# A change to a kernel

A Trainium2 kernel in raw Bass. Each change is traced through the code before it is run; then its result is given, and at the end why.

## The inputs

The reference program's inputs, by name, type and shape:

~~~text
x: float32 [1024, 512]
src: int32 [16384]
dst: int32 [16384]
L0_gnn_W: float32 [512, 512]
L0_gnn_b: float32 [512]
L0_mix_W_in: float32 [512, 512]
L0_mix_b_in: float32 [512]
L0_mix_Wq: float32 [64, 32]
L0_mix_Wk: float32 [64, 32]
L0_mix_Wv: float32 [64, 64]
L0_mix_W_out: float32 [512, 512]
L0_mix_b_out: float32 [512]
L0_ffn_gate_w: float32 [512, 16]
L0_ffn_w1: float32 [16, 512, 256]
L0_ffn_b1: float32 [16, 256]
L0_ffn_w2: float32 [16, 256, 512]
L0_ffn_b2: float32 [16, 512]
L0_ffn_sw1: float32 [512, 256]
L0_ffn_sb1: float32 [256]
L0_ffn_sw2: float32 [256, 512]
L0_ffn_sb2: float32 [512]
L1_gnn_wc: float32 [512, 512]
L1_gnn_wn: float32 [512, 512]
L1_gnn_bias: float32 [512]
L1_mix_w_qkv: float32 [512, 1536]
L1_mix_w_proj: float32 [512, 512]
L1_mix_b_proj: float32 [512]
L1_ffn_Wg: float32 [512, 64]
L1_ffn_bg: float32 [64]
L1_ffn_W1: float32 [64, 512, 256]
L1_ffn_b1: float32 [64, 256]
L1_ffn_W2: float32 [64, 256, 512]
L1_ffn_b2: float32 [64, 512]
L1_ffn_gamma: float32 [512]
L1_ffn_beta: float32 [512]
~~~

## The kernel

This version passes the check below. Parts that the changes do not touch are left out, as marked.

~~~python
from contextlib import ExitStack
import concourse.bass as bass
from concourse import mybir
ALU = mybir.AluOpType
ACT = mybir.ActivationFunctionType
AX_X = mybir.AxisListType.X
F32 = mybir.dt.float32
F16 = mybir.dt.float16
BF16 = mybir.dt.bfloat16
I32 = mybir.dt.int32
U32 = mybir.dt.uint32
RMAX = bass.bass_isa.ReduceOp.max
ds = bass.ds
P = 128
N = 1024
D = 512
NE = 16384
T = N // P
K = D // P
HEADS = 8
DH = D // HEADS
SLICE = 32
GRP = 4 * P
NG = NE // GRP
HID = 256
HJ = HID // P
E0 = 16
CAP = N // E0
E1 = 64
C = 64
U = 4
MAXT = E1 + (2 * N - E1) // C + U
MAXT -= MAXT % U
EPS = 1e-5
def build(nc, A, out):
    with ExitStack() as ctx:
        def sb(name, shape, dt=F32):
            return ctx.enter_context(nc.sbuf_tensor(name, shape, dt))
# ... lines 39 to 47 left out
        def S(name):
            name = name[:-1] if name[:-1] in adds else name
            if name not in sems:
                sems[name] = ctx.enter_context(nc.semaphore(name))
            return sems[name]
        def count(name, n):
            return S(name), n + (adds[name[:-1]] * int(name[-1]) if name[:-1] in adds else 0)
        tok0_d = nc.dram_tensor("tok0_scratch", (N, D), F32).ap()
        acc0_d = nc.dram_tensor("acc0_scratch", (N, D), F32).ap()
        slot_d = nc.dram_tensor("slot_scratch", (MAXT * C, D), F32).ap()
        X = sb("X", [P, T, D])
        XN = sb("XN", [P, T, D])
        XT = sb("XT", [P, K, N])
        H = sb("H", [P, T, D])
        CT = sb("CT", [P, T, N])
        AT = sb("AT", [P, T, N])
        B1 = sb("B1", [P, 4096])
        W = sb("W", [P, 4, K, D])
        BC = sb("BC", [P, 5, D])
        BG = sb("BG", [P, E1])
        ident = sb("ident", [P, P])
        onescol = sb("onescol", [P, 1])
        ones_b = sb("ones_b", [P, P], BF16)
        tri_b = sb("tri_b", [P, P], BF16)
        zero_b = sb("zero_b", [P, D], BF16)
        zero_f = sb("zero_f", [P, D])
        iota_h = sb("iota_h", [P, N], F16)
        iota_e = sb("iota_e", [P, E1])
        pcol_i = sb("pcol_i", [P, 1], I32)
        pcol = sb("pcol", [P, 1])
        epsc = sb("epsc", [P, 1])
        edge_c = sb("edge_c", [P, 2, P])
        gmm = sb("gmm", [NG, 2])
        gov = sb("gov", [NG, 5, T])
        gval = sb("gval", [NG, 2 * T])
        gred = sb("gred", [NG, 2 * T])
        grow = sb("grow", [1, 6, T])
        grow_i = sb("grow_i", [1, 4, T], I32)
        cols_sm = sb("cols_sm", [P, 256])
        BDQ = sb("BDQ", [P, 2 * SLICE])
        BDK = sb("BDK", [P, 2 * SLICE])
        BDV = sb("BDV", [P, 2 * DH])
        GW = sb("GW", [P, K, E0 + E1])
        B2R0 = sb("B2R0", [E0, D])
        st = sb("st", [P, T, 6])
        mv = sb("mv", [P, T, 2])
        sd = sb("sd", [P, T])
        rs = sb("rs", [P, T])
        deg = sb("deg", [P, 2 * T])
        dinv = sb("dinv", [P, T])
        rcnt = sb("rcnt", [P, T])
        kmax = sb("kmax", [P, K])
        ksum = sb("ksum", [P, K])
        krec = sb("krec", [P, K])
        qm = sb("qm", [P, T, HEADS])
        qs = sb("qs", [P, T, HEADS])
        qr = sb("qr", [P, T, HEADS])
        KV = sb("KV", [P, D])
        PR = sb("PR", [P, T, E1])
        pm = sb("pm", [P, T])
        psm = sb("psm", [P, T])
        pr_ = sb("pr_", [P, T])
        sc0 = sb("sc0", [E0, CAP])
        ix0 = sb("ix0", [E0, CAP], U32)
        ixf0 = sb("ixf0", [E0, CAP])
        scT = sb("scT", [CAP, 2 * E0])
        ic0 = sb("ic0", [CAP, E0], I32)
        icur = sb("icur", [CAP, U], I32)
        top8 = sb("top8", [P, T, 8])
        ti8 = sb("ti8", [P, T, 8], U32)
# ... lines 118 to 123 left out
        PS = ctx.enter_context(nc.psum_tensor("PS", [P, 8, 512], F32))
# ... lines 125 to 132 left out
        Hf = H[:, :, :].rearrange("p a b -> p (a b)")
        onehot_s = B1[:, 0:2048].bitcast(BF16).rearrange("p (j n) -> p j n", j=4)
        onehot_d = B1[:, 2048:2304].bitcast(BF16).rearrange("p (j n) -> p j n", j=4)
        XM = ATf[:, 0:4096].rearrange("p (c n) -> p c n", c=K)
        V = ATf[:, 4096:8192].rearrange("p (t n) -> p t n", t=T)
        Q = B1[:, :].rearrange("p (t n) -> p t n", t=T)
        OT = B1[:, :].rearrange("p (c n) -> p c n", c=K)
        KTr = XN[:, :, :].rearrange("p a b -> p (a b)").rearrange("p (c n) -> p c n", c=K)
        QT = KTr
        KR = H
        SHT = B1[:, 0:2048].rearrange("p (j n) -> p j n", j=HJ)
        PT = B1[0:E0, 2048:3072]
        PTW = B1[0:E0, 3072:4096]
        O1 = CTf[:, 0:512].rearrange("p (t e) -> p t e", t=T)
        O2 = CTf[:, 512:1024].rearrange("p (t e) -> p t e", t=T)
        MB = CTf[:, 1024:1280].bitcast(BF16).rearrange("p (t e) -> p t e", t=T)
        SWW = CTf[:, 1280:1792].rearrange("p (t e) -> p t e", t=T)
        SL = CTf[:, 1792:2304].rearrange("p (t e) -> p t e", t=T)
        SLT = CTf[:, 2304:2816].rearrange("p (t e) -> p t e", t=T)
        SWT = CTf[0:E1, 2816:3840]
# ... lines 153 to 155 left out
        EW = [ATf[:, u * 2048:(u + 1) * 2048] for u in range(U)]
        EW1 = [w[:, 0:1024].rearrange("p (k n) -> p k n", k=K) for w in EW]
        EW2 = [w[:, 1024:2048].rearrange("p (j n) -> p j n", j=HJ) for w in EW]
        def expert_space(f, n):
            g = [f[0:n, u * D:(u + 1) * D] for u in range(U)]
            at = U * D
            gt = [f[:, at + b * K * n:at + (b + 1) * K * n].rearrange("p (k n) -> p k n", k=K) for b in range(2)]
            at += 2 * K * n
            ht = [f[:, at + b * HJ * n:at + (b + 1) * HJ * n].rearrange("p (j n) -> p j n", j=HJ) for b in range(2)]
            return g, gt, ht
        G0, GT0, HT0 = expert_space(Hf, CAP)
        Y0 = [Hf[0:CAP, 2816 + b * D:2816 + (b + 1) * D] for b in range(2)]
        G1, GT1, HT1 = expert_space(Hf, C)
        Y1 = [B1[0:C, u * D:(u + 1) * D] for u in range(U)]
        YG = [CTf[:, 4096 + b * D:4096 + (b + 1) * D] for b in range(4)]
        ZR = CTf[:, 0:4096].rearrange("p (t n) -> p t n", t=T)
# ... lines 172 to 174 left out
        def _(sp):
# ... lines 176 to 189 left out
            sp.dma_start(cols_sm[:, 192:196], A["L0_mix_b_in"].rearrange("(c p) -> p c", p=P),
                         allow_slow_non_contiguous=True).then_inc(S("bias_in"), 16)
            sp.dma_start(cols_sm[:, 196:198], A["L0_ffn_sb1"].rearrange("(c p) -> p c", p=P),
                         allow_slow_non_contiguous=True).then_inc(S("bias_in"), 16)
            sp.wait_ge(*count("bd_zero", 3))
            for h in range(2):
# ... lines 196 to 221 left out
            def load0(i, u):
                e = U * i + u
                sp.dma_start(EW1[u], A["L0_ffn_w1"][ds(e, 1)].rearrange("a (k p) n -> p (a k) n", p=P)
                             ).then_inc(S(f"ew0_in{u}"), 16)
                sp.dma_start(EW2[u], A["L0_ffn_w2"][ds(e, 1)].rearrange("a (k p) n -> p (a k) n", p=P)
                             ).then_inc(S(f"ew0_in{u}"), 16)
            for u in range(U):
# ... lines 229 to 247 left out
            sp.wait_ge(*count("table_ready", 2))
            turns = sp.value_load(trow_i[0:1, P:P + 1], min_val=3, max_val=MAXT // U)
            def load1(i, u):
                e = sp.value_load(trow_i[0:1, ds(U * i + u, 1)], min_val=0, max_val=E1 - 1)
                sp.dma_start(EW1[u], A["L1_ffn_W1"][ds(e, 1)].rearrange("a (k p) n -> p (a k) n", p=P)
                             ).then_inc(S(f"ew1_in{u}"), 16)
                sp.dma_start(EW2[u], A["L1_ffn_W2"][ds(e, 1)].rearrange("a (k p) n -> p (a k) n", p=P)
                             ).then_inc(S(f"ew1_in{u}"), 16)
                sp.dma_start(G1[u], slot_d[ds((U * i + u) * C, C), :]).then_inc(S(f"ew1_in{u}"), 16)
            def store1(i, u):
                sp.wait_ge(*count("ey_done1", U * i + u + 1))
                sp.dma_start(slot_d[ds((U * i + u) * C, C), :], Y1[u]).then_inc(S(f"y1_out{u}"), 16)
            sp.wait_ge(*count("mix_ready1", T))
            sp.wait_ge(*count("dispatched", 16 * 2 * T))
# ... lines 262 to 276 left out
        def _(pool):
# ... lines 278 to 296 left out
            def gather0(i, u):
                e = U * i + u
                pool.tensor_copy(icur[:, u:u + 1], ic0[:, ds(e, 1)]).then_inc(S("icur_set"), 1)
                pool.wait_ge(*count("icur_set", e + 1))
                pool.sem_inc(S("pool_passed"))
                pool.indirect_dma_start(G0[u], None, tok0_d, bass.IndirectOffsetOnAxis(ap=icur[:, u:u + 1], axis=0)
                                        ).then_inc(S(f"g0_in{u}"), 16)
            def scatter0(i, u):
                e = U * i + u
                pool.wait_ge(*count("ey_done0", e + 1))
                pool.sem_inc(S("pool_passed"))
                pool.indirect_dma_start(acc0_d, bass.IndirectOffsetOnAxis(ap=icur[:, u:u + 1], axis=0), Y0[u % 2], None,
                                        compute_op=ALU.add).then_inc(S("scattered0"), 16)
                pool.wait_ge(*count("scattered0", 16 * (e + 1)))
# ... lines 311 to 324 left out
            for t in range(T):
                for c in range(2):
                    pool.indirect_dma_start(slot_d, bass.IndirectOffsetOnAxis(ap=slot_i[:, c, t:t + 1], axis=0),
                                            XN[:, t, :], None).then_inc(S("dispatched"), 16)
            turns = pool.value_load(trow_i[0:1, P:P + 1], min_val=3, max_val=MAXT // U)
            for u in range(U):
                pool.wait_ge(*count(f"y1_out{u}", 16 * turns))
            pool.sem_inc(S("pool_passed"))
            for t in range(T):
# ... lines 334 to 341 left out
        def _(act):
            def norm_root(n):
                act.wait_ge(*count(f"var_ready{n}", 1))
                act.activation(sd[:, :], mv[:, :, 1], ACT.Sqrt, bias=epsc[:, 0:1]).then_inc(S(f"sd_ready{n}"), 1)
            def evict_xT(n):
                for i in range(2 * K):
                    act.wait_ge(*count(f"xT_ready{n}", i + 1))
                    act.activation(XT[:, i % K, (i // K) * 512:(i // K + 1) * 512], PS[:, i % 4, :], ACT.Copy
                                   ).then_inc(S(f"xT_done{n}"), 1)
# ... lines 351 to 367 left out
            def exp_q(L):
                for t in range(T):
                    w = HEADS * (SLICE if L == 0 else DH)
                    act.wait_ge(*count(f"q_shifted{L}", t + 1))
                    act.activation(Q[:, t, 0:w], Q[:, t, 0:w], ACT.Exp).then_inc(S(f"q_exp{L}"), 1)
            def evict_v(L):
                for m in range(T):
                    act.wait_ge(*count(f"v_ready{L}", m + 1))
                    act.activation(V[:, m, :], PS[:, 4 + m % 4, :], ACT.Copy).then_inc(S(f"v_done{L}"), 1)
            def exp_k(L, g):
                act.wait_ge(*count(f"kmax_ready{L}", g + 1))
                act.activation(KTr[:, g, :], KTr[:, g, :], ACT.Exp, bias=kmax[:, g:g + 1],
                               accum_out=ksum[:, g:g + 1]).then_inc(S(f"k_exp{L}"), 1)
            def evict_kr(L):
                w = HEADS * (SLICE if L == 0 else DH)
                per = 512 // w
                for i in range(T // per):
                    act.wait_ge(*count(f"kr_ready{L}", i + 1))
                    for j in range(per):
                        ins = act.activation(KR[:, i * per + j, 0:w], PS[:, i % 4, j * w:(j + 1) * w], ACT.Copy)
                    ins.then_inc(S(f"kr_done{L}"), 1)
            def evict_qT(L):
                for i in range(2 * (2 if L == 0 else K)):
                    act.wait_ge(*count(f"qT_ready{L}", i + 1))
                    act.activation(QT[:, i // 2, (i % 2) * 512:(i % 2 + 1) * 512], PS[:, 4 + i % 4, :], ACT.Copy
                                   ).then_inc(S(f"qT_done{L}"), 1)
            def evict_oT(L):
                for i in range(2 * K):
                    act.wait_ge(*count(f"oT_ready{L}", i + 1))
                    act.activation(OT[:, i // 2, (i % 2) * 512:(i % 2 + 1) * 512], PS[:, 4 + i % 4, :], ACT.Copy
                                   ).then_inc(S(f"oT_done{L}"), 1)
            def softmax_exp(n):
                act.wait_ge(*count(f"logit_shifted{n}", 1))
                w = (E0, E1)[n]
                act.activation(PR[:, :, 0:w], PR[:, :, 0:w], ACT.Exp).then_inc(S(f"logit_exp{n}"), 1)
# ... lines 403 to 422 left out
            for i in range(2 * HJ):
                act.wait_ge(*count("sh_ready", i + 1))
                act.activation(SHT[:, i // 2, (i % 2) * 512:(i % 2 + 1) * 512], PS[:, 4 + i % 4, :],
                               ACT.Gelu_apprx_tanh, bias=cols_sm[:, 196 + i // 2:197 + i // 2]
                               ).then_inc(S("sh_done"), 1)
            def expert(L, i, u, first):
                e = U * i + u
                n, gt, ht = (CAP, GT0, HT0) if L == 0 else (C, GT1, HT1)
                b = u % 2
                act.wait_ge(*count(f"eT_ready{L}", e + 1))
                if not (first and u < 2):
                    act.wait_ge(*count(f"eh_ready{L}", e - 1))
                act.activation(gt[b].rearrange("p k n -> p (k n)"), PS[:, b, 0:K * n], ACT.Copy
                               ).then_inc(S(f"eT_done{L}"), 1)
                act.wait_ge(*count(f"eh_ready{L}", e + 1))
                if not (first and u < 2):
                    act.wait_ge(*count(f"ey_ready{L}", e - 1))
                if L == 1:
                    x = act.value_load(trow_i[0:1, ds(e, 1)], min_val=0, max_val=E1 - 1)
                    bias = [cols_sm[:, ds(x + (32 + j * E1), 1)] for j in range(HJ)]
                else:
                    bias = [cols_sm[:, ds(e + j * E0, 1)] for j in range(HJ)]
                for j in range(HJ):
                    ins = act.activation(ht[b][:, j, :], PS[:, 2 + b, j * n:(j + 1) * n],
                                         ACT.Gelu_apprx_tanh if L == 0 else ACT.Relu, bias=bias[j])
                ins.then_inc(S(f"eh_done{L}"), 1)
            for u in range(U):
                expert(0, 0, u, True)
            with act.Fori(1, E0 // U) as i:
                for u in range(U):
                    expert(0, i, u, False)
            norm_root(2)
            evict_xT(2)
# ... lines 456 to 473 left out
            act.wait_ge(*count("table_ready", 2))
            turns = act.value_load(trow_i[0:1, P:P + 1], min_val=3, max_val=MAXT // U)
            for u in range(U):
                expert(1, 0, u, True)
            with act.Fori(1, turns) as i:
                for u in range(U):
                    expert(1, i, u, False)
            norm_root(4)
        @block.tensor
        def _(pe):
            def tr(bank, c0, in_, w=P):
                rows = in_.shape[0]
                return pe.transpose(PS[0:w, bank, c0:c0 + rows], in_, ident[0:rows, 0:rows])
            def transposes(n):
                for i in range(2 * K):
                    half, k = i // K, i % K
                    pe.wait_ge(*count(f"xn_ready{n}", 4 * (half + 1)))
                    if i >= 4:
                        pe.wait_ge(*count(f"xT_done{n}", i - 3))
                    for j in range(4):
                        ins = tr(i % 4, j * P, XN[:, 4 * half + j, k * P:(k + 1) * P])
                    ins.then_inc(S(f"xT_ready{n}"), 1)
            def token_rows(name, base, pairs, done, width=D):
                for m in range(T):
                    if m >= 4:
                        pe.wait_ge(*count(done, m - 3))
                    for n, (left, right) in enumerate(pairs):
                        ins = pe.matmul(PS[:, base + m % 4, 0:width], left[:, m * P:(m + 1) * P], right,
                                        start=(n == 0), stop=(n == len(pairs) - 1))
                    ins.then_inc(S(name), 1)
            pe.wait_ge(*count("consts", 7))
            pe.wait_ge(*count("edge_f_ready", 2))
            pe.wait_ge(*count("small_in", 32))
            tr(0, 0, edge_f[:, 0, :])
            tr(0, P, edge_f[:, 1, :]).then_inc(S("small_ready"), 1)
            for j in range(HJ):
                tr(1, j * E0, rows_sm[0:E0, 0, j * P:(j + 1) * P])
                ins = tr(1, 32 + j * E1, rows_sm[0:E1, 1, j * P:(j + 1) * P])
            ins.then_inc(S("small_ready"), 1)
            pe.wait_ge(*count("gnnw_in", 16))
            for k in range(K):
                for j in range(K):
                    ins = tr(4 + k, j * P, W[:, 0, j, k * P:(k + 1) * P])
                ins.then_inc(S("wT_ready"), 1)
            pe.wait_ge(*count("small_done", 2))
            transposes(0)
            pe.nop().then_inc(S("onehot_free"), 4)
            pe.wait_ge(*count("xT_done0", 2 * K))
            pe.wait_ge(*count("zeros_ready", 2))
            pe.wait_ge(*count("grow_ready", 1))
            for m in range(T):
                if m >= 2:
                    pe.wait_ge(*count("ct_done", 2 * (m - 1)))
                banks = [PS[:, 2 * (m % 2) + h, :] for h in range(2)]
                for h in range(2):
                    pe.matmul(banks[h], zero_b[:, 0:P], zero_b[:, :], start=True, stop=False)
                groups = pe.value_load(grow_i[0:1, 1, m:m + 1], min_val=1, max_val=NG)
                before = pe.value_load(grow_i[0:1, 2, m:m + 1], min_val=0, max_val=NG * m)
                with pe.Fori(0, groups) as i:
                    for j in range(4):
                        pe.wait_ge(*count("onehot_ready", (before + i) * 4 + (j + 1)))
                        pe.matmul(banks[0], onehot_d[:, j, :], onehot_s[:, j, 0:512], start=False, stop=False)
                        pe.matmul(banks[1], onehot_d[:, j, :], onehot_s[:, j, 512:1024], start=False, stop=False
                                  ).then_inc(S("onehot_free"), 1)
                pe.matmul(banks[0], zero_b[:, 0:P], zero_b[:, :], start=False, stop=True)
                pe.matmul(banks[1], zero_b[:, 0:P], zero_b[:, :], start=False, stop=True).then_inc(S("ct_ready"), 1)
            pe.wait_ge(*count("ct_done", 2 * T))
            pe.wait_ge(*count("at_done", T))
            for side, mat in ((0, AT), (1, CT)):
                for m in range(T):
                    for k in range(T):
                        ins = pe.matmul(PS[:, 4 + side, m:m + 1], mat[:, k, m * P:(m + 1) * P], onescol[:, :],
                                        start=(k == 0), stop=(k == T - 1))
            ins.then_inc(S("deg_ready"), 1)
            pe.wait_ge(*count("wT_done", K))
            token_rows("h_ready0", 0, [(XT[:, k], W[:, 3, k, :]) for k in range(K)], "h_done0")
            pe.wait_ge(*count("h_scaled", T))
            pe.wait_ge(*count("deg_done", 1))
            token_rows("gnn_ready0", 4, [(AT[:, k], H[:, k, :]) for k in range(T)], "gnn_done0")
            pe.wait_ge(*count("win_in", 16))
            for i in range(2 * K):
                if i < 4:
                    pe.wait_ge(*count("gnn_done0", T))
                else:
                    pe.wait_ge(*count("xm_done", i - 3))
                for k in range(K):
                    ins = pe.matmul(PS[:, 4 + i % 4, :], W[:, 1, k, (i // 2) * P:(i // 2 + 1) * P],
                                    XT[:, k, (i % 2) * 512:(i % 2 + 1) * 512], start=(k == 0), stop=(k == K - 1))
# ... lines 562 to 564 left out
            for i in range(4):
                g, half = i // 2, i % 2
                for s in range(2):
                    ins = pe.matmul(PS[s * 64:(s + 1) * 64, i % 4, :], BDK[:, :],
                                    XM[:, 2 * g + s, half * 512:(half + 1) * 512], start=True, stop=True,
                                    skip_group_check=True)
                ins.then_inc(S("k_ready0"), 1)
            for m in range(T):
                if m >= 4:
                    pe.wait_ge(*count("v_done0", m - 3))
                for c in range(K):
                    ins = pe.matmul(PS[:, 4 + m % 4, c * P:(c + 1) * P], XM[:, c, m * P:(m + 1) * P], BDV[:, :],
                                    start=True, stop=True, skip_group_check=True)
                ins.then_inc(S("v_ready0"), 1)
            for m in range(T):
# ... lines 580 to 583 left out
                for c in range(K):
                    ins = pe.matmul(PS[:, m % 4, c * 64:(c + 1) * 64], XM[:, c, m * P:(m + 1) * P], BDQ[:, :],
                                    start=True, stop=True, skip_group_check=True)
                ins.then_inc(S("q_ready0"), 1)
            def attend(L):
                groups = 2 if L == 0 else K
                w = groups * P
                per = 512 // w
# ... lines 592 to 618 left out
                for i in range(2 * K):
                    c, half = i // 2, i % 2
                    if i >= 4:
                        pe.wait_ge(*count(f"oT_done{L}", i - 3))
                    g, at = (c // 2, (c % 2) * P) if L == 0 else (c, 0)
                    pe.matmul(PS[:, 4 + i % 4, :], KV[:, g * vw + at:g * vw + at + P], QT[:, g, half * 512:(half + 1) * 512],
                              start=True, stop=True).then_inc(S(f"oT_ready{L}"), 1)
                pe.wait_ge(*count(f"oT_done{L}", 2 * K))
            attend(0)
# ... lines 628 to 633 left out
            for m in range(T):
                for k in range(K):
                    ins = pe.matmul(PS[:, 0, m * E0:(m + 1) * E0], XT[:, k, m * P:(m + 1) * P], GW[:, k, 0:E0],
                                    start=(k == 0), stop=(k == K - 1), skip_group_check=True)
            ins.then_inc(S("logit_ready0"), 1)
            pe.wait_ge(*count("shared_in", 32))
# ... lines 640 to 655 left out
                    ins = pe.matmul(PS[:, 4 + m % 4, :], SHT[:, j, m * P:(m + 1) * P], W[:, 0, 2 + j, :],
                                    start=(j == 0), stop=(j == HJ - 1))
                ins.then_inc(S("shared_ready"), 1)
            pe.wait_ge(*count("top_ready", 2))
            tr(0, 0, ixf0[:, :], CAP)
            tr(0, E0, sc0[:, :], CAP).then_inc(S("scT_ready"), 1)
            pe.wait_ge(*count("shared_done", T))
            for m in range(T):
                if m >= 4:
                    pe.wait_ge(*count("rb_done0", m - 3))
                pe.matmul(PS[:, 4 + m % 4, :], PTW[:, m * P:(m + 1) * P], B2R0[:, :], start=True, stop=True
                          ).then_inc(S("rb_ready0"), 1)
            pe.wait_ge(*count("rb_done0", T))
            pe.wait_ge(*count("scT_done", 1))
            def expert_T(L, e, u, i):
                n, g = (CAP, G0) if L == 0 else (C, G1)
                if L == 0:
                    pe.wait_ge(*count(f"g0_in{u}", (i + 1) * 16))
                else:
                    pe.wait_ge(*count(f"ew1_in{u}", (i + 1) * 48))
                pe.sem_inc(S("pe_passed"))
                for k in range(K):
                    ins = tr(u % 2, k * n, g[u][:, k * P:(k + 1) * P])
                ins.then_inc(S(f"eT_ready{L}"), 1)
            def expert(L, i, u, first=False, last=False):
                e = U * i + u
                n, gt, ht = (CAP, GT0, HT0) if L == 0 else (C, GT1, HT1)
                b = u % 2
                pe.wait_ge(*count(f"eT_done{L}", e + 1))
                if L == 0:
                    pe.wait_ge(*count(f"ew0_in{u}", (i + 1) * 32))
                for j in range(HJ):
                    for k in range(K):
                        ins = pe.matmul(PS[:, 2 + b, j * n:(j + 1) * n], EW1[u][:, k, j * P:(j + 1) * P], gt[b][:, k, :],
                                        start=(k == 0), stop=(k == K - 1), skip_group_check=True)
                ins.then_inc(S(f"eh_ready{L}"), 1)
                if not last:
                    if u < U - 1:
                        expert_T(L, e + 1, u + 1, i)
                    else:
                        expert_T(L, e + 1, 0, i + 1)
                pe.wait_ge(*count(f"eh_done{L}", e + 1))
                if not (first and u < 2):
                    pe.wait_ge(*count(f"ey_done{L}", e - 1))
                for j in range(HJ):
                    ins = pe.matmul(PS[0:n, 4 + b, :], ht[b][:, j, :], EW2[u][:, j, :],
                                    start=(j == 0), stop=(j == HJ - 1))
                ins.then_inc(S(f"ey_ready{L}"), 1)
            expert_T(0, 0, 0, 0)
            for u in range(U):
                expert(0, 0, u, first=True)
            with pe.Fori(1, E0 // U - 1) as i:
                for u in range(U):
                    expert(0, i, u)
            for u in range(U):
                expert(0, E0 // U - 1, u, last=(u == U - 1))
            transposes(2)
            pe.wait_ge(*count("ey_done0", E0))
            pe.wait_ge(*count("xT_done2", 2 * K))
            pe.wait_ge(*count("wn_in", 16))
            token_rows("h_ready1", 4, [(XT[:, k], W[:, 3, k, :]) for k in range(K)], "h_done1")
            pe.wait_ge(*count("wk_in", 16))
            for i in range(2 * K):
                c, half = i // 2, i % 2
                if i >= 4:
                    pe.wait_ge(*count("k_done1", i - 3))
                for k in range(K):
                    ins = pe.matmul(PS[:, i % 4, :], W[:, 0, k, c * P:(c + 1) * P],
                                    XT[:, k, half * 512:(half + 1) * 512], start=(k == 0), stop=(k == K - 1))
                ins.then_inc(S("k_ready1"), 1)
            pe.wait_ge(*count("h_done1", T))
            pe.wait_ge(*count("wv_in", 16))
            token_rows("v_ready1", 4, [(XT[:, k], W[:, 2, k, :]) for k in range(K)], "v_done1")
            pe.wait_ge(*count("k_done1", 2 * K))
            pe.wait_ge(*count("wq_in", 16))
            token_rows("q_ready1", 0, [(XT[:, k], W[:, 1, k, :]) for k in range(K)], "q_done1")
            pe.wait_ge(*count("v_done1", T))
            token_rows("gnn_ready1", 4, [(CT[:, k], H[:, k, :]) for k in range(T)], "gnn_done1")
            pe.wait_ge(*count("gnn_done1", T))
            attend(1)
# ... lines 736 to 742 left out
            for m in range(T):
                for k in range(K):
                    ins = pe.matmul(PS[:, 0, m * E1:(m + 1) * E1], XT[:, k, m * P:(m + 1) * P], GW[:, k, E0:],
                                    start=(k == 0), stop=(k == K - 1), skip_group_check=True)
            ins.then_inc(S("logit_ready1"), 1)
            pe.wait_ge(*count("mb_ready", 1))
            for m in range(T):
                for q in range(m + 1):
                    pe.matmul(PS[:, 1, m * E1:(m + 1) * E1], tri_b[:, :] if q == m else ones_b[:, :], MB[:, q, :],
                              start=(q == 0), stop=(q == m), skip_group_check=True)
            for q in range(T):
                ins = pe.matmul(PS[:, 2, 0:E1], ones_b[:, :], MB[:, q, :], start=(q == 0), stop=(q == T - 1))
            ins.then_inc(S("place_ready"), 1)
            pe.wait_ge(*count("ecol_ready", 1))
            tr(3, 0, ecol[:, :], 1).then_inc(S("erow_ready"), 1)
            pe.wait_ge(*count("sww_ready", 1))
            for m in range(T):
                ins = tr(4 + m // 4, (m % 4) * P, SWW[:, m, :], E1)
            ins.then_inc(S("swT_ready"), 1)
            pe.wait_ge(*count("swT_done", 2))
            pe.wait_ge(*count("late_in", 48))
            for m in range(T):
                if m >= 2:
                    pe.wait_ge(*count("rb_done1", m - 1))
                pe.matmul(PS[:, 6 + m % 2, :], SWT[:, m * P:(m + 1) * P], B2R1[:, :], start=True, stop=True
                          ).then_inc(S("rb_ready1"), 1)
            pe.wait_ge(*count("table_ready", 2))
            turns = pe.value_load(trow_i[0:1, P:P + 1], min_val=3, max_val=MAXT // U)
            expert_T(1, 0, 0, 0)
            for u in range(U):
                expert(1, 0, u, first=True)
            with pe.Fori(1, turns - 1) as i:
                for u in range(U):
                    expert(1, i, u)
            for u in range(U):
                expert(1, turns - 1, u, last=(u == U - 1))
        @block.vector
        def _(dve):
            own = [0]
            def step(ins):
                ins.then_inc(S("dve_step"), 1)
                own[0] += 1
            def settle():
                dve.wait_ge(*count("dve_step", own[0]))
            def stats(src):
                for t in range(T):
                    step(dve.bn_stats(st[:, t, :], src[:, t, :]))
                settle()
                for t in range(T):
                    step(dve.bn_aggr(mv[:, t, :], st[:, t, :]))
                settle()
            def norm(n, src, dst, name):
                stats(src)
                dve.engine_nop().then_inc(S(f"var_ready{n}"), 1)
                dve.wait_ge(*count(f"sd_ready{n}", 1))
                step(dve.reciprocal(rs[:, :], sd[:, :]))
                settle()
                for t in range(T):
                    dve.tensor_scalar(dst[:, t, :], src[:, t, :], mv[:, t, 0:1], rs[:, t:t + 1],
                                      ALU.subtract, ALU.mult).then_inc(S(name), 1)
            dve.wait_ge(*count("consts", 7))
            step(dve.tensor_copy(iota_h[:, :], iota_i[:, :]))
            step(dve.tensor_copy(iota_e[:, :], iota_i[:, 0:E1]))
            step(dve.tensor_copy(pcol[:, :], pcol_i[:, :]))
# ... lines 807 to 811 left out
            settle()
            step(dve.tensor_scalar(gov[:, 0, :], iota_i[0:NG, 0:N:P], gmm[:, 1:2], None, ALU.is_le))
            step(dve.tensor_scalar(gov[:, 1, :], iota_i[0:NG, P - 1:N:P], gmm[:, 0:1], None, ALU.is_ge))
            step(dve.tensor_scalar(gov[:, 3, 0:1], pcol[0:NG, :], -1.0, float(NG), ALU.mult, ALU.add))
            step(dve.tensor_scalar(gov[:, 3, 1:2], pcol[0:NG, :], 1.0, None, ALU.add))
            settle()
            step(dve.tensor_tensor(gov[:, 2, :], gov[:, 0, :], gov[:, 1, :], ALU.mult))
            settle()
            dve.tensor_scalar(gval[:, 0:T], gov[:, 2, :], gov[:, 3, 0:1], None, ALU.mult).then_inc(S("gval_ready"), 1)
            dve.tensor_scalar(gval[:, T:2 * T], gov[:, 2, :], gov[:, 3, 1:2], None, ALU.mult
                              ).then_inc(S("gval_ready"), 1)
            dve.wait_ge(*count("small_ready", 2))
            dve.tensor_copy(edge_c[:, :, :].rearrange("p a b -> p (a b)"), PS[:, 0, 0:2 * P]
                            ).then_inc(S("small_done"), 1)
            dve.tensor_copy(cols_sm[:, 0:160], PS[:, 1, 0:160]).then_inc(S("small_done"), 1)
# ... lines 827 to 831 left out
            step(dve.tensor_scalar(grow[:, 0, :], gred[0:1, 0:T], -1.0, float(NG), ALU.mult, ALU.add))
            settle()
            step(dve.tensor_scalar(grow[:, 1, :], grow[:, 0, :], float(NG - 1), None, ALU.min))
            settle()
            step(dve.tensor_tensor(grow[:, 2, :], gred[0:1, T:2 * T], grow[:, 1, :], ALU.subtract))
            settle()
            step(dve.tensor_scalar(grow[:, 3, :], grow[:, 2, :], 1.0, None, ALU.max))
            step(dve.memset(grow[:, 5, :], 0.0))
            settle()
            step(dve.tensor_tensor_scan(grow[:, 4, :], grow[:, 3, :], grow[:, 5, :], 0.0, ALU.add, ALU.add))
            step(dve.tensor_copy(grow_i[:, 0, :], grow[:, 1, :]))
            step(dve.tensor_copy(grow_i[:, 1, :], grow[:, 3, :]))
            settle()
            step(dve.tensor_tensor(grow[:, 5, :], grow[:, 4, :], grow[:, 3, :], ALU.subtract))
            settle()
            dve.tensor_copy(grow_i[:, 2, :], grow[:, 5, :]).then_inc(S("grow_ready"), 1)
            dve.wait_ge(*count("grow_ready", 1))
            for m in range(T):
                first = dve.value_load(grow_i[0:1, 0, m:m + 1], min_val=0, max_val=NG - 1)
                groups = dve.value_load(grow_i[0:1, 1, m:m + 1], min_val=1, max_val=NG)
                before = dve.value_load(grow_i[0:1, 2, m:m + 1], min_val=0, max_val=NG * m)
                with dve.Fori(0, groups) as i:
                    group = nc.s_assert_within(first + i, 0, NG - 1, skip_runtime_bounds_check_because=
                                               "first + groups is at most NG, as the table is worked out")
                    for j in range(4):
                        c = group * 4 + j
                        dve.wait_ge(*count("onehot_free", (before + i) * 4 + (j + 1)))
                        dve.tensor_scalar(onehot_d[:, j, :], iota_h[:, m * P:(m + 1) * P], edge_c[:, 1, ds(c, 1)],
                                          None, ALU.is_equal).then_inc(S("onehot_part"), 1)
                        dve.tensor_scalar(onehot_s[:, j, :], iota_h[:, :], edge_c[:, 0, ds(c, 1)],
                                          None, ALU.is_equal).then_inc(S("onehot_ready"), 1)
                dve.wait_ge(*count("ct_done", 2 * (m + 1)))
                step(dve.tensor_scalar(AT[:, m, :], CT[:, m, :], 1.0, None, ALU.min))
                settle()
                dve.tensor_tensor(AT[:, m, m * P:(m + 1) * P], AT[:, m, m * P:(m + 1) * P], ident[:, :], ALU.max
                                  ).then_inc(S("at_done"), 1)
            dve.wait_ge(*count("deg_ready", 1))
            step(dve.tensor_scalar(deg[:, 0:T], PS[:, 4, 0:T], 1e-30, None, ALU.max))
            dve.tensor_copy(deg[:, T:2 * T], PS[:, 5, 0:T]).then_inc(S("deg_done"), 1)
            dve.wait_ge(*count("deg_done", 1))
            settle()
            step(dve.reciprocal(rcnt[:, :], deg[:, T:2 * T]))
            dve.wait_ge(*count("degroot_ready", 1))
            dve.reciprocal(dinv[:, :], sd[:, :]).then_inc(S("dinv_ready"), 1)
            dve.wait_ge(*count("dinv_ready", 1))
            dve.wait_ge(*count("bias_in", 16 * 8))
            for m in range(T):
                dve.wait_ge(*count("h_ready0", m + 1))
                dve.tensor_tensor(H[:, m, :], PS[:, m % 4, :], BC[:, 0, :], ALU.add).then_inc(S("h_done0"), 1)
            for m in range(T):
                dve.wait_ge(*count("gnn_ready0", m + 1))
                dve.scalar_tensor_tensor(X[:, m, :], PS[:, 4 + m % 4, :], dinv[:, m:m + 1], X[:, m, :],
                                         ALU.mult, ALU.add).then_inc(S("gnn_done0"), 1)
            def key_max(L, g):
                step(dve.tensor_reduce(kmax[:, g:g + 1], KTr[:, g, :], AX_X, ALU.max, negate=True))
                settle()
                dve.engine_nop().then_inc(S(f"kmax_ready{L}"), 1)
            def q_rows(L):
                w = SLICE if L == 0 else DH
                for m in range(T):
                    dve.wait_ge(*count(f"q_ready{L}", m + 1))
                    ps = PS[:, m % 4, 0:HEADS * w].rearrange("p (h s) -> p h s", h=HEADS)
                    q = Q[:, m, 0:HEADS * w].rearrange("p (h s) -> p h s", h=HEADS)
                    step(dve.tensor_reduce(qm[:, m, :], ps, AX_X, ALU.max))
                    settle()
                    dve.tensor_tensor(q, ps, qm[:, m, :].unsqueeze(2).to_broadcast([P, HEADS, w]), ALU.subtract
                                      ).then_inc(S(f"q_shifted{L}"), 1)
                    dve.wait_ge(*count(f"q_shifted{L}", m + 1))
                    dve.engine_nop().then_inc(S(f"q_done{L}"), 1)
            def q_soft(L):
                w = SLICE if L == 0 else DH
                for m in range(T):
                    q = Q[:, m, 0:HEADS * w].rearrange("p (h s) -> p h s", h=HEADS)
                    dve.wait_ge(*count(f"q_exp{L}", m + 1))
                    step(dve.tensor_reduce(qs[:, m, :], q, AX_X, ALU.add))
                    settle()
                    step(dve.reciprocal(qr[:, m, :], qs[:, m, :]))
                    settle()
                    dve.tensor_tensor(q, q, qr[:, m, :].unsqueeze(2).to_broadcast([P, HEADS, w]), ALU.mult
                                      ).then_inc(S(f"q_soft{L}"), 1)
            def contexts(L):
                groups, hpg, w = (2, 4, SLICE) if L == 0 else (K, 2, DH)
                dve.wait_ge(*count(f"k_exp{L}", groups))
                step(dve.reciprocal(krec[:, 0:groups], ksum[:, 0:groups]))
                settle()
                for g in range(groups):
                    dve.wait_ge(*count(f"kv_ready{L}", g + 1))
                    for h in range(hpg):
                        r = slice(h * w, (h + 1) * w)
                        ins = dve.tensor_scalar(KV[r, g * (D // groups) + h * DH:g * (D // groups) + (h + 1) * DH], PS[r, g, h * DH:(h + 1) * DH],
                                                krec[r, g:g + 1], None, ALU.mult)
                        if h < hpg - 1:
                            step(ins)
# ... lines 925 to 966 left out
            settle()
            for r in range(CAP // 8):
                s8 = sc0[:, r * 8:(r + 1) * 8]
                step(dve.max(s8, PTW))
# ... lines 971 to 977 left out
                dve.tensor_tensor(X[:, m, :], X[:, m, :], PS[:, 4 + m % 4, :], ALU.add).then_inc(S("shared_done"), 1)
            step(dve.tensor_scalar(PTW, PTW, 0.0, None, ALU.is_lt))
            dve.tensor_copy(ixf0[:, :], ix0[:, :]).then_inc(S("top_ready"), 1)
            settle()
            dve.tensor_tensor(PTW, PTW, PT, ALU.mult).then_inc(S("top_ready"), 1)
            dve.wait_ge(*count("scT_ready", 1))
            step(dve.tensor_copy(scT[:, :], PS[0:CAP, 0, 0:2 * E0]))
            settle()
            dve.tensor_copy(ic0[:, :], scT[:, 0:E0]).then_inc(S("ic0_ready"), 1)
# ... lines 987 to 992 left out
            for m in range(T):
                dve.tensor_tensor(X[:, m, :], X[:, m, :], BC[:, 2, :], ALU.add).then_inc(S("resid0_ready"), 1)
            def expert_out(L, i, u, first):
                e = U * i + u
                dve.wait_ge(*count(f"ey_ready{L}", e + 1))
                if L == 0:
                    if not (first and u < 2):
                        dve.wait_ge(*count("scattered0", 16 * (e - 1)))
                    dve.tensor_scalar(Y0[u % 2], PS[0:CAP, 4 + u % 2, :], scT[:, ds(e + E0, 1)], None, ALU.mult
                                      ).then_inc(S("ey_done0"), 1)
                else:
                    if not first:
                        dve.wait_ge(*count(f"y1_out{u}", 16 * i))
                    dve.tensor_copy(Y1[u], PS[0:C, 4 + u % 2, :]).then_inc(S("ey_done1"), 1)
            for u in range(U):
                expert_out(0, 0, u, True)
            with dve.Fori(1, E0 // U) as i:
                for u in range(U):
                    expert_out(0, i, u, False)
            dve.wait_ge(*count("acc0_in", 16))
            norm(2, X, XN, "xn_ready2")
            dve.wait_ge(*count("xT_done2", 2 * K))
            for i in range(2 * K):
                dve.wait_ge(*count("k_ready1", i + 1))
                k = KTr[:, i // 2, (i % 2) * 512:(i % 2 + 1) * 512]
                dve.tensor_scalar(k, PS[:, i % 4, :], 0.0, None, ALU.min).then_inc(S("k_low"), 1)
                dve.wait_ge(*count("k_elu", i + 1))
                dve.scalar_tensor_tensor(k, PS[:, i % 4, :], 0.0, k, ALU.max, ALU.add).then_inc(S("k_done1"), 1)
# ... lines 1021 to 1132 left out
_INS = ['x', 'src', 'dst', 'L0_gnn_W', 'L0_gnn_b', 'L0_mix_W_in', 'L0_mix_b_in', 'L0_mix_Wq', 'L0_mix_Wk',
# ... lines 1134 to 1137 left out
def kernel(**inputs):
# ... lines 1139 to 1144 left out
    for name in _INS:
        a = _np.ascontiguousarray(inputs[name])
        arrays[f"in_{name}_dram"] = a
        aps[name] = nc.dram_tensor(f"in_{name}_dram", a.shape, _mybir.dt.from_np(a.dtype), kind="ExternalInput").ap()
    out = nc.dram_tensor("out_0_dram", (N, D), _mybir.dt.float32, kind="ExternalOutput").ap()
# ... lines 1150 to 1153 left out
~~~

## The check

Each version is built for the chip and then run in the instruction-level simulator with its race detector on. The run must end, and the outputs must be finite and agree with the reference within bounds. A version can fail by a data race, a semaphore race, a deadlock, NaN or inf, wrong values, a read of memory that it has not written, or a refusal by the build. The simulator fills memory that was never written with NaN and refuses most reads of bytes that still belong to an earlier tile.

## Change 1, to the kernel above

~~~diff
--- before.py
+++ after.py
@@ -77,6 +77,7 @@
         pcol = sb("pcol", [P, 1])
         epsc = sb("epsc", [P, 1])
         edge_c = sb("edge_c", [P, 2, P])
+        ends = sb("ends", [P, 2, 4])
         gmm = sb("gmm", [NG, 2])
         gov = sb("gov", [NG, 5, T])
         gval = sb("gval", [NG, 2 * T])
@@ -517,7 +518,7 @@
                 ins.then_inc(S("wT_ready"), 1)
             pe.wait_ge(*count("small_done", 2))
             transposes(0)
-            pe.nop().then_inc(S("onehot_free"), 4)
+            pe.nop().then_inc(S("onehot_free"), 2)
             pe.wait_ge(*count("xT_done0", 2 * K))
             pe.wait_ge(*count("zeros_ready", 2))
             pe.wait_ge(*count("grow_ready", 1))
@@ -531,10 +532,12 @@
                 before = pe.value_load(grow_i[0:1, 2, m:m + 1], min_val=0, max_val=NG * m)
                 with pe.Fori(0, groups) as i:
                     for j in range(4):
-                        pe.wait_ge(*count("onehot_ready", (before + i) * 4 + (j + 1)))
+                        if j % 2 == 0:
+                            pe.wait_ge(*count("onehot_ready", (before + i) * 2 + (j // 2 + 1)))
                         pe.matmul(banks[0], onehot_d[:, j, :], onehot_s[:, j, 0:512], start=False, stop=False)
-                        pe.matmul(banks[1], onehot_d[:, j, :], onehot_s[:, j, 512:1024], start=False, stop=False
-                                  ).then_inc(S("onehot_free"), 1)
+                        ins = pe.matmul(banks[1], onehot_d[:, j, :], onehot_s[:, j, 512:1024], start=False, stop=False)
+                        if j % 2 == 1:
+                            ins.then_inc(S("onehot_free"), 1)
                 pe.matmul(banks[0], zero_b[:, 0:P], zero_b[:, :], start=False, stop=True)
                 pe.matmul(banks[1], zero_b[:, 0:P], zero_b[:, :], start=False, stop=True).then_inc(S("ct_ready"), 1)
             pe.wait_ge(*count("ct_done", 2 * T))
@@ -677,9 +680,8 @@
                 for k in range(K):
                     ins = tr(u % 2, k * n, g[u][:, k * P:(k + 1) * P])
                 ins.then_inc(S(f"eT_ready{L}"), 1)
-            def expert(L, i, u, first=False, last=False):
-                e = U * i + u
-                n, gt, ht = (CAP, GT0, HT0) if L == 0 else (C, GT1, HT1)
+            def expert_h(L, e, u, i):
+                n, gt = (CAP, GT0) if L == 0 else (C, GT1)
                 b = u % 2
                 pe.wait_ge(*count(f"eT_done{L}", e + 1))
                 if L == 0:
@@ -689,11 +691,14 @@
                         ins = pe.matmul(PS[:, 2 + b, j * n:(j + 1) * n], EW1[u][:, k, j * P:(j + 1) * P], gt[b][:, k, :],
                                         start=(k == 0), stop=(k == K - 1), skip_group_check=True)
                 ins.then_inc(S(f"eh_ready{L}"), 1)
-                if not last:
-                    if u < U - 1:
-                        expert_T(L, e + 1, u + 1, i)
-                    else:
-                        expert_T(L, e + 1, 0, i + 1)
+            def expert(L, i, u, first=False, last=False):
+                e = U * i + u
+                n, ht = (CAP, HT0) if L == 0 else (C, HT1)
+                b = u % 2
+                if not (last and u == U - 1):
+                    expert_h(L, e + 1, (u + 1) % U, i + (u + 1) // U)
+                if not (last and u >= U - 2):
+                    expert_T(L, e + 2, (u + 2) % U, i + (u + 2) // U)
                 pe.wait_ge(*count(f"eh_done{L}", e + 1))
                 if not (first and u < 2):
                     pe.wait_ge(*count(f"ey_done{L}", e - 1))
@@ -701,14 +706,18 @@
                     ins = pe.matmul(PS[0:n, 4 + b, :], ht[b][:, j, :], EW2[u][:, j, :],
                                     start=(j == 0), stop=(j == HJ - 1))
                 ins.then_inc(S(f"ey_ready{L}"), 1)
-            expert_T(0, 0, 0, 0)
+            def experts_begin(L):
+                expert_T(L, 0, 0, 0)
+                expert_h(L, 0, 0, 0)
+                expert_T(L, 1, 1, 0)
+            experts_begin(0)
             for u in range(U):
                 expert(0, 0, u, first=True)
             with pe.Fori(1, E0 // U - 1) as i:
                 for u in range(U):
                     expert(0, i, u)
             for u in range(U):
-                expert(0, E0 // U - 1, u, last=(u == U - 1))
+                expert(0, E0 // U - 1, u, last=True)
             transposes(2)
             pe.wait_ge(*count("ey_done0", E0))
             pe.wait_ge(*count("xT_done2", 2 * K))
@@ -768,14 +777,14 @@
                           ).then_inc(S("rb_ready1"), 1)
             pe.wait_ge(*count("table_ready", 2))
             turns = pe.value_load(trow_i[0:1, P:P + 1], min_val=3, max_val=MAXT // U)
-            expert_T(1, 0, 0, 0)
+            experts_begin(1)
             for u in range(U):
                 expert(1, 0, u, first=True)
             with pe.Fori(1, turns - 1) as i:
                 for u in range(U):
                     expert(1, i, u)
             for u in range(U):
-                expert(1, turns - 1, u, last=(u == U - 1))
+                expert(1, turns - 1, u, last=True)
         @block.vector
         def _(dve):
             own = [0]
@@ -853,13 +862,18 @@
                 with dve.Fori(0, groups) as i:
                     group = nc.s_assert_within(first + i, 0, NG - 1, skip_runtime_bounds_check_because=
                                                "first + groups is at most NG, as the table is worked out")
+                    dve.wait_ge(*count("onehot_ready", (before + i) * 2))
+                    dve.tensor_copy(ends[:, :, :], edge_c[:, :, ds(group * 4, 4)]).then_inc(S("ends_set"), 1)
+                    dve.wait_ge(*count("ends_set", before + i + 1))
                     for j in range(4):
-                        c = group * 4 + j
-                        dve.wait_ge(*count("onehot_free", (before + i) * 4 + (j + 1)))
-                        dve.tensor_scalar(onehot_d[:, j, :], iota_h[:, m * P:(m + 1) * P], edge_c[:, 1, ds(c, 1)],
-                                          None, ALU.is_equal).then_inc(S("onehot_part"), 1)
-                        dve.tensor_scalar(onehot_s[:, j, :], iota_h[:, :], edge_c[:, 0, ds(c, 1)],
-                                          None, ALU.is_equal).then_inc(S("onehot_ready"), 1)
+                        if j % 2 == 0:
+                            dve.wait_ge(*count("onehot_free", (before + i) * 2 + (j // 2 + 1)))
+                        dve.tensor_scalar(onehot_d[:, j, :], iota_h[:, m * P:(m + 1) * P], ends[:, 1, j:j + 1],
+                                          None, ALU.is_equal)
+                        ins = dve.tensor_scalar(onehot_s[:, j, :], iota_h[:, :], ends[:, 0, j:j + 1],
+                                                None, ALU.is_equal)
+                        if j % 2 == 1:
+                            ins.then_inc(S("onehot_ready"), 1)
                 dve.wait_ge(*count("ct_done", 2 * (m + 1)))
                 step(dve.tensor_scalar(AT[:, m, :], CT[:, m, :], 1.0, None, ALU.min))
                 settle()
~~~

### Trace

1. Hunks in order.
 - `ends = sb("ends", [P, 2, 4])`: a new fp32 buffer, 32 bytes per partition.
 - PE: `pe.nop().then_inc(S("onehot_free"), 2)` replaces 4 initial credits.
 - PE count loop: waits on `onehot_ready` and increments of `onehot_free` go from once per slot j to once per pair of slots.
 - PE experts: `expert` is split. `expert_h` (bank 2+b) for e+1 and `expert_T` (bank u%2) for e+2 now precede the output matmul of e (bank 4+b).
 - `experts_begin`, the `last=True` calls and the L=1 calls follow from that.
 - DVE: per group, a copy of four columns of `edge_c` into `ends`, a new semaphore `ends_set`, increments per pair, and `onehot_part` dropped.

2. `ends`: written by `dve.tensor_copy(ends[:, :, :], edge_c[:, :, ds(group * 4, 4)])`. NG is 16384/512 = 32, so group is at most 31 and the slice ends at 128, the width of `edge_c`. The source is [P,2,4] and the destination is [P,2,4], both fp32 in SBUF. Growth is 32 bytes; allocations are partly left out, so no total can be formed.

3. Is `ends` read before its write lands? The Trainium skill's VectorE page says a same-engine read of a just-written scalar is stale without a semaphore. The code has `.then_inc(S("ends_set"), 1)` and `dve.wait_ge(*count("ends_set", before + i + 1))`. `before` is the exclusive sum of earlier groups, from `grow[:, 4] - grow[:, 3]`, so the first trip waits for 1, and the trip at m with before=5, i=2 waits for 8, which is exactly that copy's increment. The read is fenced.

4. Is `ends` overwritten while the previous group still reads it? `dve.wait_ge(*count("onehot_ready", (before + i) * 2))` comes before the copy. Group 0 waits for 0, which is met at once; group 1 waits for 2, the increment on `onehot_s` at j=3, the last reader. VectorE is a strict FIFO, and the unincremented `onehot_d` and j=2 writes precede it. The new instruction writes `ends` only after that. Only DVE increments `onehot_ready`.

5. Pair accounting, with p as the global pair number.
 - DVE waits for `onehot_free` at p+1: p=0 wants 1, p=1 wants 2, both from the nop's 2. p=2 (slots 0,1 again) wants 3, which needs PE's release of pair 0. In general p needs 2+(p-2)+1 = p+1, so pair p-2 has been consumed.
 - PE waits for `onehot_ready` at `(before + i) * 2 + (j // 2 + 1)` = p+1, which is the increment after both slots of pair p.
 - PE releases on the banks[1] matmul of j=1 or j=3. The TensorE page says matmuls start and end in program order, so the three earlier matmuls of the pair have finished reading.
 - The last pair of a block needs nothing from the next block, and PE then raises `ct_ready`.
 Credits and waits agree, and no cycle arises since DVE runs at most two pairs ahead.

6. Does dropping `onehot_part` leave a waiter stranded? No printed line waits on it, and its original use was an increment only. The PE wait has always been on `onehot_ready`, raised by the later `onehot_s`. Left-out lines cannot be examined.

7. Expert order on PE: T0 h0 T1 | h1 T2 y0 | h2 T3 y1 | h3 T4 y2 | h4 T5 y3 and so on. Indices: at u=2, `expert_T(L, e+2, 0, i+1)`; at u=3, h for slot 0 of i+1 and T for slot 1 of i+1. With E0=16: turn 0, loop i=1,2, last i=3. In the last turn, u=0 does h13, T14; u=1 does h14, T15; u=2 does h15 only; u=3 neither. Each of the 16 occurs once. For L=1, turns is at least 3, with loop 1..turns-2 and the last at turns-1, so the same shape holds and `pe_passed` gets the same increments, in order of e.

8. Transpose bank e%2: may T(e+2) overwrite T(e) before ScalarE reads it? h(e+1) sits just before and waited `eT_done` at e+2, which covers e. T1 uses bank 1 after h0, the same order as before. Closed by `pe.wait_ge(*count(f"eT_done{L}", e + 1))` in `expert_h`.

9. Bank 2+b: h(e+1) overwrites h(e-1), which the activation must have read. `expert(e-1)` waited `eh_done` at e before y(e-1), earlier on PE. For e=2: h3 overwrites h1's bank 3; expert(1) waited `eh_done` 2. Ordered. For h1, moved before y0, bank 3 in L=1 last held `tr(3, 0, ecol[:, :], 1)`. The reader of that row is left out; PE has waited `table_ready` 2 before the experts, and h1 also waits for `eT_done` 2. In L=0 the earlier users of bank 3 are evicted in lines partly left out, before `scT_done`. Nothing printed shows a reader still at work there.

10. SBUF buffers. `gt[b]`: ScalarE writes for e+2 after `eh_ready` e+1, so h(e) has read it; at e+2=2 that is 1. `ht[b]`: ScalarE writes for e+2 after `ey_ready` e+1, so y(e) has read it. At two buffers each, the lookahead does not exceed this, because T goes to PSUM and h(e+1) reads the other `gt`. The y banks keep `ey_done` e-1.

11. Does a cycle form between PE and ScalarE? h0 needs eT_done 1, which needs T0 only. h1 needs the eviction of T1, after gelu 0, which needs h0. y0 needs eh_done 1: ready. ScalarE at e=2 evicts T2 after `eh_ready` 1, then needs h2, which PE issues after y0 and after eT_done 3; then `ey_ready` 1, given by y0. At e=9: gelu 9 needs h9 (issued in expert 8) and y7 (expert 7); h10 needs the eviction of T10, after gelu 9; PE in expert 9 has only y8 behind it, which needs gelu 8. Progress continues. The last y15 needs eh_done 16, which needs h15, issued in expert 14.

12. Do the loads keep up with the extra lookahead? T(e+2) now waits for gather e+2 before y(e). G0 and EW have four slots, so slot e+2 needs only expert e-2 to be done, and y(e-2) and y(e-1) are already issued. `scatter0` for e-2 needs ey_done0 at e-1, which DVE gives after y(e-2). The pool and SP loop bodies are left out; with the natural order of scatter e then gather e+4, a margin remains. An order that ties a load to a much later expert is not visible.

13. Is a DMA wait met by later increments? T(e) and h(e) still precede y(e) on PE, so any reload gated by expert e's output still comes after the PE waits on `g0_in`, `ew0_in` and `ew1_in`. `transposes(2)` reuses banks 0 to 3: PE has waited `eT_done` 16 in h15 and `eh_done` 16 in expert 15.

14. Weighing: no fault was found in the printed code. The riskiest new accesses are the reuse of `ends`, closed by the `onehot_ready` wait at (before+i)*2, and h(e+1) ahead of y(e), closed by the `eh_done` wait in expert e-1. Remaining doubt lies in the left-out pool and SP loop order and in a possible unseen waiter. The forecast is a pass.

Verdict before the run: it passes the check (chance of passing: 85 in 100).

### Result

The version passed the check.

## Why change 1 passed

A near version failed with a data race:

~~~text
RaceCondition: Single-core race (core 0)
WRITE(ends) without proper synchronization with prior op READ(ends) which is DVE instruction #54, but this WRITE is only synchronized with DVE instructions through #53.
Prior Instruction I-3891 : DVE TensorScalarPtr wait:S[onehot_free]>=R[DVE_tmp_3888] out=[dt.bfloat16@B1_set+4096:[[8192, 128], [1, 128]]] in=[dt.float16@iota_h_set:[[1024, 128], [1, 128]], dt.float32@ends_set+4:[[8, 128], [1, 1]]] op0=AluOpType.is_equal reverse0=False op1=AluOpType.bypass reverse1=False apply_transpose=False is_tensor_scalar_addr=False is_scalar_tensor_tensor=False is_tensor_tensor_scan=False negate_second_output=False 
[cut]
~~~

From that version to this one:

~~~diff
--- before.py
+++ after.py
@@ -863,4 +863,5 @@
                     group = nc.s_assert_within(first + i, 0, NG - 1, skip_runtime_bounds_check_because=
                                                "first + groups is at most NG, as the table is worked out")
+                    dve.wait_ge(*count("onehot_ready", (before + i) * 2))
                     dve.tensor_copy(ends[:, :, :], edge_c[:, :, ds(group * 4, 4)]).then_inc(S("ends_set"), 1)
                     dve.wait_ge(*count("ends_set", before + i + 1))
~~~

The easiest place to break is the single `ends` buffer. It is rewritten for every group while eight compares per group read it as a scalar operand. The deciding rule, from the message and the code, is that a rewrite must be ordered after the completion of every earlier reader, even on the same engine.

The line that does this is `dve.wait_ge(*count("onehot_ready", (before + i) * 2))`. Each earlier group adds 2 to `onehot_ready`, the second time on the j=3 `onehot_s` compare, its last reader of `ends`. Group 1 therefore waits for 2 before its copy.

The near version lacks exactly that line. Its message names WRITE(ends) against READ(ends) by DVE instruction #54, with synchronization only through #53. The printed reader has `ends_set+4` as scalar and `B1_set+4096` as output, which is `onehot_d` at j=0. Instruction #53 is likely the `ends` copy that the `ends_set` wait covers. The credits on `onehot_free` did not give the checker that order.

The following wait on `ends_set` fences the opposite direction, copy before read. The Trainium skill's VectorE page says that a same-engine scalar operand can otherwise be read stale. Before the change the compares read `edge_c` directly, so there was no reused scalar buffer to protect.

The trace in hindsight. Step 4 decided it: it asked whether `ends` is overwritten while still read, and closed it with the `onehot_ready` wait that the near version lacks. The recount agrees: group 1 waits for 2, before=5 with i=2 waits for `ends_set` 8, pair p needs p+1 credits, and experts 0 to 15 each appear once. 

Steps 2, 6, 9 and 12 touched left-out lines: the space total, an unseen waiter on `onehot_part`, earlier users of bank 3, and the pool and SP loop order. Step 12's "natural order" was a guess. The pass settles these doubts for the simulated run; a run on a chip is not run.

To carry over. When a per-group staging buffer is added on VectorE, check two waits: one for the copy before its readers, and one for the last reader of the previous group before the next copy, even though all of them sit on one engine.
